# A change to a kernel

A Trainium2 kernel in raw Bass. Each change is traced through the code before it is run; then its result is given, and at the end why.

## The inputs

From the reference program:

~~~python
kernel_name = 'mk_xattn_ffn_d2_seqx_r8_46f43a'
~~~

The reference program's inputs, by name, type and shape:

~~~text
x: float32 [16, 256, 128]
ctx_1024: float32 [16, 1601, 128]
itok_BxS_0_7: int32 [16, 256]
itok_BxS_0_4092: int32 [16, 256]
L0_xattn_Wqj: float32 [128, 128]
L0_xattn_Wkj: float32 [128, 128]
L0_xattn_Wvj: float32 [128, 128]
L0_xattn_Wqi: float32 [128, 128]
L0_xattn_Wki: float32 [128, 128]
L0_xattn_Wvi: float32 [128, 128]
L0_xattn_Wout: float32 [128, 128]
L0_xattn_gain: float32 []
L0_xattn_council_weights: float32 [2]
L0_ffn_Wg: float32 [8, 128]
L0_ffn_bg: float32 [8]
L0_ffn_bias: float32 [8]
L0_ffn_W1: float32 [8, 512, 128]
L0_ffn_b1: float32 [8, 512]
L0_ffn_W2: float32 [8, 128, 512]
L0_ffn_b2: float32 [8, 128]
L0_ffn_Ws1: float32 [512, 128]
L0_ffn_bs1: float32 [512]
L0_ffn_Ws2: float32 [128, 512]
L0_ffn_bs2: float32 [128]
L1_xattn_Wq: float32 [128, 128]
L1_xattn_bq: float32 [128]
L1_xattn_Wk: float32 [128, 128]
L1_xattn_bk: float32 [128]
L1_xattn_Wv: float32 [128, 128]
L1_xattn_bv: float32 [128]
L1_xattn_Wo: float32 [128, 128]
L1_xattn_bo: float32 [128]
L1_ffn_Wm: float32 [128, 128]
L1_ffn_bm: float32 [128]
L1_ffn_expert_emb: float32 [16, 16]
L1_ffn_W1: float32 [16, 16, 64]
L1_ffn_b1: float32 [16, 64]
L1_ffn_W2: float32 [16, 64, 16]
L1_ffn_b2: float32 [16, 16]
L1_ffn_Wo: float32 [128, 128]
L1_ffn_bo: float32 [128]
~~~

## The kernel

This version passes the check below. Parts that the changes do not touch are left out, as marked.

~~~python
from contextlib import ExitStack
import numpy as np
import concourse.bass as bass
from concourse import mybir
F32 = mybir.dt.float32
F32R = mybir.dt.float32r
I32 = mybir.dt.int32
ALU = mybir.AluOpType
ACT = mybir.ActivationFunctionType
AX = mybir.AxisListType.X
P = 128
BATCH, SEQ, D = 16, 256, 128
CTX = 1601
TOKENS = BATCH * SEQ
TILES = TOKENS // P
BT = 4
# ... lines 17 to 25 left out
HEADS, DK = 16, 8
HG = 4
GROUPS = HEADS // HG
KT = -(-CTX // P)
CTXP = KT * P
QT = SEQ // P
SCORE_SCALE1 = 1.0 / float(np.sqrt(DK))
KCH = [(i, min(512, CTX - i)) for i in range(0, CTX, 512)]
# ... lines 34 to 36 left out
class Chain:
    def __init__(self, eng, sem):
        self.eng, self.sem, self.base, self.n = eng, sem, 0, 0
    def mark(self, ins):
        ins.then_inc(self.sem, 1)
        self.n += 1
        return ins
    def settle(self):
        self.eng.wait_ge(self.sem, self.base + self.n)
    def step(self, ins):
        self.mark(ins)
        self.settle()
        return ins
    def at(self, base):
        self.base, self.n = base, 0
def wait(eng, sem, value):
    if isinstance(value, int) and value <= 0:
        return
    eng.wait_ge(sem, value)
# ... lines 56 to 63 left out
        x_sb = top.enter_context(nc.sbuf_tensor("x_sb", [P, TILES, D], F32))
        ident = top.enter_context(nc.sbuf_tensor("ident", [P, P], F32))
# ... lines 66 to 76 left out
        def sb(name, shape):
            return ctx.enter_context(nc.sbuf_tensor(f"{tag}_{name}", shape, F32))
# ... lines 79 to 87 left out
    def take(self, nc, x_sb, t):
        nc.vector.bn_stats(self.stats[:, bass.ds(t, 1), :].rearrange("p a s -> p (a s)"),
                           x_sb[:, bass.ds(t, 1), :].rearrange("p a d -> p (a d)")).then_inc(self.taken, 1)
# ... lines 91 to 116 left out
        def sb(name, shape, dt=F32):
            return ctx.enter_context(nc.sbuf_tensor("A_" + name, shape, dt))
        def ps(name, shape):
            return ctx.enter_context(nc.psum_tensor("A_" + name, shape, F32))
        def sem(name):
            return ctx.enter_context(nc.semaphore("A_" + name))
        DOTS = BT * 2 * WIN
        wq = sb("wq", [P, 2, D])
        wk = sb("wk", [P, 2, D])
        wv = sb("wv", [P, 2, D])
# ... lines 127 to 142 left out
        xt = sb("xt", [P, 2, BT, P])
# ... lines 144 to 146 left out
        probs = sb("probs", [P, 2, WIN, TILES])
# ... lines 148 to 323 left out
                def add_to_stream(k, parity):
                    dve.wait_ge(s_o, k + 1)
                    to = x_sb[:, k * BT:(k + 1) * BT, :]
                    V.tensor_tensor(to, to, ps_o[parity][:], ALU.add).then_inc(s_x1, 1)
                    dve.wait_ge(s_x1, k + 1)
                    for t in range(k * BT, (k + 1) * BT):
                        norm_after.take(nc, x_sb, t)
# ... lines 331 to 406 left out
        def sb(name, shape):
            return ctx.enter_context(nc.sbuf_tensor("B_" + name, shape, F32))
        self.io = io
# ... lines 410 to 418 left out
        self.all = 16 * 7
    def start(self, sp):
        io, s_w = self.io, self.s_w
        for to, name in ((self.w_gate[:], "WgT"), (self.b_up[:], "b_up"), (self.b_down[:], "b_down"),
                         (self.w_up[:], "w_up")):
# ... lines 424 to 428 left out
def expert_layer(nc, io, x_sb, ident, norm, norm_after, loads, loads_after):
    with ExitStack() as ctx:
        def sb(name, shape, dt=F32):
            return ctx.enter_context(nc.sbuf_tensor("B_" + name, shape, dt))
        def ps(name, shape):
            return ctx.enter_context(nc.psum_tensor("B_" + name, shape, F32))
        def sem(name):
            return ctx.enter_context(nc.semaphore("B_" + name))
# ... lines 437 to 442 left out
        xt = sb("xt", [P, BT, P])
# ... lines 444 to 479 left out
        with nc.Block() as block:
# ... lines 481 to 579 left out
            def _(pool):
                for e in range(GROUPS0):
                    pool.wait_ge(s_w_hi, e + 1)
                    nc.gpsimd.tensor_tensor(w_up_lo[:, e, :], w_up[:, e, :], w_up_hi[:, e, :].bitcast(F32),
                                            ALU.subtract).then_inc(s_w_lo, 1)
            @block.vector
            def _(dve):
# ... lines 587 to 594 left out
                def normalize(k, parity):
                    wait(dve, s_tr, k - 1)
                    for i in range(BT):
                        norm.apply(nc, x_sb, k * BT + i, xn[:, parity, i, :]).then_inc(s_xn, 1)
                def scores(k):
                    dve.wait_ge(s_logit, k + 1)
                    chain.at(setup + STEPS * k)
                    for i in range(2):
                        src = ps_g[:, 0:BT * EXPERTS0].rearrange("p (i e) -> p i e", i=BT) if i == 0 else score[:]
                        ins = V.tensor_tensor(score[:], src, b_gate[:, i:i + 1, :].to_broadcast([P, BT, EXPERTS0]),
                                              ALU.add)
                        chain.step(ins) if i == 0 else ins.then_inc(s_z, 1)
                def gates(k, parity):
# ... lines 608 to 620 left out
                    V.tensor_tensor(gate[:, parity, :, 0:EXPERTS0], chosen[:, 0], score[:], ALU.mult).then_inc(s_gate, 1)
                    assert chain.n == STEPS - 1, chain.n
                    dve.wait_ge(s_gate, k + 1)
                STEPS = 1 + 5 * 2 + 1 + 1
                def split_inputs(k, parity):
                    dve.wait_ge(s_xt, k + 1)
                    V.tensor_copy(xt_hi[:, parity], xt[:]).then_inc(s_xt_hi, 1)
                    dve.wait_ge(s_xt_hi, k + 1)
                    V.tensor_tensor(xt_lo[:, parity], xt[:], xt_hi[:, parity].bitcast(F32),
                                    ALU.subtract).then_inc(s_parts, 1)
                def sums(k, parity, last, turn):
                    gates(k, parity)
                    for e in range(GROUPS0):
# ... lines 634 to 636 left out
                        if e == EXPERTS0:
                            V.tensor_tensor(acc[:], acc[:], ps_e[e % 2][:], ALU.add).then_inc(s_acc, BT)
                            dve.wait_ge(s_acc, BT * GROUPS0 * (k + 1))
                            to = x_sb[:, bass.ds(k * BT, BT), :]
                            V.tensor_tensor(to, to, acc[:], ALU.add).then_inc(s_x2, 1)
# ... lines 642 to 645 left out
                        for i in range(BT):
# ... lines 647 to 649 left out
                            else:
                                ins = V.scalar_tensor_tensor(acc[:, i, :], ps_e[e % 2][:, i, :], g, acc[:, i, :],
# ... lines 652 to 665 left out
class HeadAttentionLoads:
    def __init__(self, ctx, nc, io):
        def sb(name, shape):
            return ctx.enter_context(nc.sbuf_tensor("C_" + name, shape, F32))
        self.io = io
        self.weights = [sb(name, shape) for name, shape in (
# ... lines 672 to 688 stand in the diff
        for p in range(2):
            sp.dma_start(self.ctx_t[:, p, :], io["ctx_t"][p]).then_inc(self.s_ctx[p], 16)
def head_attention(nc, io, x_sb, ident, norm, norm_after, loads):
    EXP_LIMIT = 60.0
    PAIRS_KT = (KT - 1) // 2
    SPAN = 2 * PAIRS_KT + 1
    STEPS = 2 * SPAN
    UNITS = 2 * STEPS
    SRING = 3
# ... lines 698 to 703 stand in the diff
        def ps(name, shape):
            return ctx.enter_context(nc.psum_tensor("C_" + name, shape, F32))
# ... lines 706 to 721 stand in the diff
        xt = sb("xt", [P, QT, P])
        q_t = sb("q_t", [P, SEQ])
        q_hi = sb("q_hi", [P, SEQ], F32R)
        q_lo = sb("q_lo", [P, SEQ], F32R)
        q_bound = sb("q_bound", [P, SEQ])
# ... lines 727 to 734 stand in the diff
        den_t = sb("den_t", [P, GROUPS, SEQ])
# ... lines 736 to 742 stand in the diff
        s_q_split = sem("s_q_split")
        s_placed = [sem(f"s_placed{i}") for i in range(2)]
        s_xn = sem("s_xn")
        s_job = sem("s_job")
        s_job_done = sem("s_job_done")
        s_score = sem("s_score")
        s_exp = sem("s_exp")
        s_av = sem("s_av")
        s_o_read = sem("s_o_read")
# ... lines 752 to 784 stand in the diff
                return [(2 * pair, 2 * s), (2 * pair, 2 * s + 1)]
            if s == PAIRS_KT:
                return [(2 * pair, KT - 1), (2 * pair + 1, KT - 1)]
# ... lines 788 to 791 left out
        def bank_before(parity, n):
            at = n - 1
            while (bank(parity, at) if at >= 0 else bank(1 - parity, UNITS + at)) != bank(parity, n):
                at -= 1
# ... lines 796 to 812 stand in the diff
                    if not sums and parity == 0:
                        sp.wait_ge(s_blank, 1)
                    for g in range(GROUPS):
                        for product, part in enumerate((k_hi, k_hi, k_lo)):
                            sp.dma_start(keys[product::4, parity, g, 0:CTX].bitcast(F32),
                                         part[32 * g:32 * g + 32, 0:CTX].bitcast(F32)).then_inc(s_placed[parity], 16)
                    sp.wait_ge(s_q_split, p + 1)
                    for g in range(GROUPS):
                        for product, part in enumerate((q_hi, q_lo, q_hi)):
                            sp.dma_start(queries[product::4, parity, g, :].bitcast(F32),
# ... lines 823 to 845 stand in the diff
                def job(p, parity, turn, n, kind, arg):
                    wait(pe, s_job_done, NJ * p + n)
                    if kind == "turn":
                        pe.wait_ge(s_xn, QT * (p + 1))
# ... lines 850 to 897 stand in the diff
                    for i, (g, kt) in enumerate(cells(step)):
                        for j in range(HG):
                            rows = slice(32 * j, 32 * j + 32)
# ... lines 901 to 905 left out
                def weigh(k, parity, step):
                    pe.wait_ge(s_exp, UNITS * k + 2 * step + 2)
                    if step % SPAN == 0:
                        wait(pe, s_o_read, 2 * k + step // SPAN)
                    for i, (g, kt) in enumerate(cells(step)):
                        for j in range(HG):
                            m = T.matmul(ps_o[32 * j:32 * j + 2 * DK, g % 2, :], values[:, parity, kt, g * HG + j, :],
                                         probs[:, slot(parity, 2 * step + j // 2), j % 2, i, :],
                                         start=(kt == (0 if g % 2 == 0 else KT - 1)),
# ... lines 915 to 937 stand in the diff
                        if n >= LAG:
                            weigh(k, parity, n - LAG)
# ... lines 940 to 949 stand in the diff
                for n, (kind, arg) in enumerate(FIRST_JOBS[:BEFORE_SCORES]):
                    if kind == "turn":
                        pe.wait_ge(s_const, 2)
                    job(0, 0, 0, n, kind, arg)
                maxima(0, 0, 0, BEFORE_SCORES)
# ... lines 955 to 961 stand in the diff
                def exps(k, parity, last, turn):
                    for n in range(UNITS):
                        act.wait_ge(s_score, UNITS * k + n + 1)
                        wait(act, s_av, STEPS * k + (n - PRING) // 2 + 1)
# ... lines 966 to 968 left out
            @block.gpsimd
            def _(pool):
                G = nc.gpsimd
# ... lines 972 to 977 stand in the diff
                chain.step(G.memset(values[:, :, 0:KT - 1].rearrange("p a k h v -> p a (k h v)"), 1.0))
                chain.step(G.memset(values[:, :, KT - 1].rearrange("p a h v -> p a (h v)"), 0.0))
# ... lines 980 to 985 stand in the diff
                V = nc.vector
                rows = CTX - (KT - 1) * P
                chain.mark(V.memset(ps_o[:], 0.0))
                chain.mark(V.memset(den_t[:], 1.0))
                chain.mark(V.memset(ones[:], 1.0))
                def job(p, parity, turn, n, kind, arg):
                    first = isinstance(p, int) and p == 0
                    if kind == "turn":
                        for i in range(QT):
                            norm.apply(nc, x_sb, QT * p + i, xn[:, i, :]).then_inc(s_xn, 1)
                    dve.wait_ge(s_job, NJ * p + n + 1)
                    done = None
                    if kind == "turn":
                        done = V.tensor_copy(xt[:].rearrange("p i t -> p (i t)"), ps_p[:, 0:SEQ])
                    elif kind == "query":
                        chain.step(V.tensor_scalar(q_t[:], ps_p[:, 0:SEQ], bqk[:, 0:1], None, ALU.add))
                        chain.mark(V.tensor_copy(q_hi[:], q_t[:]))
                        chain.step(V.scalar_tensor_tensor(q_bound[:], q_t[:], -1.0, q_t[:], ALU.mult, ALU.max))
# ... lines 1004 to 1031 stand in the diff
                            bv[0:r, :].rearrange("p (h d) -> p h d", h=HEADS).unsqueeze(1).to_broadcast([r, n_kt, HEADS, DK]),
                            ALU.add)
                    elif kind == "bound":
                        chain.step(V.tensor_reduce(over[0:HEADS, 0:1], ps_p[0:HEADS, 0:SEQ], AX, ALU.max))
                        done = V.tensor_scalar(over[0:HEADS, 1:2], over[0:HEADS, 0:1], EXP_LIMIT / SCORE_SCALE1, None, ALU.is_gt)
                    else:
# ... lines 1038 to 1091 stand in the diff
                        if n in TAKE_AT:
                            if TAKE_AT[n] == 0:
                                take_o(k, parity, 0)
                            elif not first:
# ... lines 1096 to 1128 stand in the diff
            return ctx.enter_context(nc.sbuf_tensor("D_" + name, shape, dt))
        def ps(name, shape):
            return ctx.enter_context(nc.psum_tensor("D_" + name, shape, F32))
        def sem(name):
            return ctx.enter_context(nc.semaphore("D_" + name))
        HG1 = H1 // 2
        EG = 2
# ... lines 1136 to 1144 left out
        part = sb("part", [P, 1])
# ... lines 1146 to 1149 left out
        bo = sb("bo", [P, D])
# ... lines 1151 to 1154 left out
        xt = sb("xt", [P, BLOCK])
# ... lines 1156 to 1172 left out
        ps_p = ps("ps_p", [P, BLOCK])
# ... lines 1174 to 1181 left out
        s_job_done = sem("s_job_done")
# ... lines 1183 to 1190 left out
        s_place = sem("s_place")
# ... lines 1192 to 1212 left out
        def jobs(last):
            at = {**GATES, **({} if last else PREPARE)}
            return {u: (n, at[u]) for n, u in enumerate(sorted(at))}
        def jobs_before(k):
            return NPREP + (NPREP + NGATE) * k
        with nc.Block() as block:
# ... lines 1219 to 1377 left out
            def _(dve):
# ... lines 1379 to 1452 left out
                def gating(k, parity, v):
                    dve.wait_ge(s_down, QUADS * k + v + 1)
                    if v % EG == 0:
                        wait(dve, s_wo, HP * k + v // EG - 1)
                        to = gated[:, v // EG % 2]
                    else:
                        wait(dve, s_gated, HP * k + v // EG)
                        to = gated1[:]
                    V.scalar_tensor_tensor(to, ps_e[:], b_down[:, v % EG:v % EG + 1], gate[:, v % 2],
                                           ALU.add, ALU.mult).then_inc(s_read, 1)
                def add_to_stream(k):
                    dve.wait_ge(s_wo, HP * (k + 1))
                    to = x_sb[:, bass.ds(BT * k, BT), :]
                    V.tensor_tensor(to, to, ps_o[:], ALU.add).then_inc(s_dve_x, 1)
                def experts(k, parity, last, turn):
                    first = isinstance(k, int) and k == 0
                    at = jobs(last)
# ... lines 1470 to 1497 left out
                for n, u in enumerate(sorted(PREPARE)):
# ... lines 1499 to 1507 left out
                    if n == 2:
# ... lines 1509 to 1513 left out
                        V.scalar_tensor_tensor(both, both.bitcast(F32), part[:], flat, ALU.mult,
                                               ALU.add).then_inc(s_const, 1)
# ... lines 1516 to 1523 left out
    io = {n: nc.dram_tensor(n + "_dram", a.shape, mybir.dt.from_np(a.dtype), kind="ExternalInput").ap()
          for n, a in arrays.items()}
# ... lines 1526 to 1529 left out
def lay_out(inputs):
# ... lines 1531 to 1544 left out
    def get(name):
        return np.asarray(inputs[name])
# ... lines 1547 to 1557 left out
        a["L1_xattn_" + n] = c(get("L1_xattn_" + n))
    a["L1_xattn_bqk"] = c(np.stack([get("L1_xattn_bq"), get("L1_xattn_bk")], axis=1))
    a["L1_xattn_bv"], a["L1_xattn_bo"] = c(get("L1_xattn_bv")), c(get("L1_xattn_bo"))
# ... lines 1561 to 1575 stand in the diff
    a["L1_ffn_Wm"], a["L1_ffn_bm"] = c(get("L1_ffn_Wm")), c(get("L1_ffn_bm")[:, None])
    emb, emb_bd = get("L1_ffn_expert_emb"), blank((H1, HD1, H1, E1), f)
    w1, w_up = get("L1_ffn_W1").reshape(PAIRS, 2, HD1, I1), blank((2, 4, HD1, 2, PAIRS, 2, I1), f)
# ... lines 1579 to 1588 left out
        for product in range(4):
# ... lines 1590 to 1603 left out
~~~

## The check

Each version is built for the chip and then run in the instruction-level simulator with its race detector on. The run must end, and the outputs must be finite and agree with the reference within bounds. A version can fail by a data race, a semaphore race, a deadlock, NaN or inf, wrong values, a read of memory that it has not written, or a refusal by the build. The simulator fills memory that was never written with NaN and refuses most reads of bytes that still belong to an earlier tile.

## Change 1, to the kernel above

~~~diff
--- before.py
+++ after.py
@@ -672,17 +672,15 @@
             ("wq", [P, D]), ("wk", [P, D]), ("wv", [P, D]), ("wo", [P, GROUPS, D]), ("bqk", [P, 2]), ("bv", [P, D]),
             ("bo", [P, D]))]
         self.head_sum = sb("head_sum", [P, HEADS])
-        self.place_m = sb("place_m", [HEADS, GROUPS, P])
         self.ctx_t = sb("ctx_t", [P, 2, CTX])
         self.s_w = ctx.enter_context(nc.semaphore("C_s_w"))
-        self.all = 16 * 9
+        self.all = 16 * 8
         self.s_ctx = [ctx.enter_context(nc.semaphore(f"C_s_ctx{i}")) for i in range(2)]
     def start(self, sp):
         io, s_w = self.io, self.s_w
         wq, wk, wv, wo, bqk, bv, bo = self.weights
         for to, name in ((wq, "L1_xattn_Wq"), (wk, "L1_xattn_Wk"), (wv, "L1_xattn_Wv"), (wo, "L1_xattn_Wo_strips"),
-                         (bqk, "L1_xattn_bqk"), (self.head_sum, "head_sum"),
-                         (self.place_m, "place_m")):
+                         (bqk, "L1_xattn_bqk"), (self.head_sum, "head_sum")):
             sp.dma_start(to[:], io[name]).then_inc(s_w, 16)
         for to, name in ((bv, "bv"), (bo, "bo")):
             sp.dma_start(to[:], io["L1_xattn_" + name].partition_broadcast(P)).then_inc(s_w, 16)
@@ -698,6 +696,9 @@
     PRING = 8
     LAG = 2
     PLACE_DMAS = 2 * 3 * GROUPS + 1
+    KEY_AT = [(i, min(256, CTX - i)) for i in range(0, CTX, 256)]
+    TOP_CHUNKS = 4
+    TOP_STEP = (CTX - 512) // (TOP_CHUNKS - 1)
     with ExitStack() as ctx:
         def sb(name, shape, dt=F32):
             return ctx.enter_context(nc.sbuf_tensor("C_" + name, shape, dt))
@@ -706,16 +707,16 @@
         def sem(name):
             return ctx.enter_context(nc.semaphore("C_" + name))
         wq, wk, wv, wo, bqk, bv, bo = loads.weights
-        head_sum, place_m, ctx_t = loads.head_sum, loads.place_m, loads.ctx_t
+        head_sum, ctx_t = loads.head_sum, loads.ctx_t
         s_w, W_ALL, s_ctx = loads.s_w, loads.all, loads.s_ctx
         ones = sb("ones", [P, 1])
         blank = sb("blank", [32, GROUPS * SEQ], F32R)
-        place_m_r = sb("place_m_r", [HEADS, GROUPS, P], F32R)
-        place_r = sb("place_r", [P, 2, GROUPS, P], F32R)
+        stage = sb("stage", [P, HG, P], F32R)
         k_t = sb("k_t", [P, CTX])
         k_hi = sb("k_hi", [P, CTX], F32R)
         k_lo = sb("k_lo", [P, CTX], F32R)
         ends = sb("ends", [P, 4])
+        ends_part = sb("ends_part", [P, 2, len(KEY_AT)])
         keys = sb("keys", [P, 2, GROUPS, CTXP], F32R)
         values = sb("values", [P, 2, KT, HEADS, 2 * DK])
         xn = sb("xn", [P, QT, D])
@@ -727,8 +728,9 @@
         queries = sb("queries", [P, 2, GROUPS, SEQ], F32R)
         over = sb("over", [P, 2])
         flag = sb("flag", [1, 2], I32)
-        top_part = sb("top_part", [P, QT, HEADS, len(KCH)])
-        top_m = sb("top_m", [P, QT, HEADS])
+        top_part = sb("top_part", [P, GROUPS * QT * TOP_CHUNKS, HG])
+        top_m = sb("top_m", [P, GROUPS, QT, HG])
+        top_q = sb("top_q", [P, QT, HEADS])
         minus_m = sb("minus_m", [HEADS, SEQ], F32R)
         probs = sb("probs", [P, PRING, 2, 2, SEQ])
         o_t = sb("o_t", [P, 2, GROUPS, SEQ])
@@ -736,7 +738,9 @@
         ps_s = [ps(f"ps_s{i}", [P, 2, 2, SEQ]) for i in range(SRING)]
         ps_o = ps("ps_o", [P, 2, SEQ])
         ps_p = ps("ps_p", [P, 512])
-        s_place = sem("s_place")
+        s_zero = sem("s_zero")
+        s_minus = sem("s_minus")
+        s_lowered = [sem(f"s_lowered{i}") for i in range(2)]
         s_const = sem("s_const")
         s_blank = sem("s_blank")
         s_split = sem("s_split")
@@ -752,33 +756,33 @@
         s_den = sem("s_den")
         s_fin = sem("s_fin")
         s_fin_read = sem("s_fin_read")
+        s_fin_added = sem("s_fin_added")
+        s_inverted = sem("s_inverted")
+        s_divided = sem("s_divided")
         s_top = sem("s_top")
         s_top_read = sem("s_top_read")
         s_dve = sem("s_dve")
         s_pool = sem("s_pool")
-        s_dve_fin = sem("s_dve_fin")
+        s_stage = sem("s_stage")
         s_seen_pe = sem("s_seen_pe")
         s_seen_dve = sem("s_seen_dve")
-        JOBS = ([("key", i) for i in range(len(KCH))] + [("turn", 0), ("query", 0)]
-                + [("value", i) for i in range(0, KT, 4)] + [("bound", 0), ("count", 0)])
+        VALUES = range(0, KT, 2)
+        JOBS = ([("key", i) for i in range(len(KEY_AT))] + [("turn", 0), ("query", 0), ("bound", 0), ("count", 0)]
+                + [("value", i) for i in VALUES])
         FIRST_JOBS = sorted(JOBS, key=lambda job: (job[0] == "value"))
         BEFORE_SCORES = [kind for kind, _ in FIRST_JOBS].index("value")
         NJ = len(JOBS)
-        JOB_AT = dict(zip((3, 4, 5, 6, 11, 12, 13, 14, 15, 16, 19, 22), range(NJ)))
+        JOB_AT = {u: n for n, u in enumerate((*range(7), *range(8, 15), *range(19, 23)))}
         assert len(JOB_AT) == NJ
-        FIN_AT = {17: 0, 20: 1, 23: 2}
+        FIN_AT = {15: 0, 16: 1, 17: 2, 18: 3}
+        INVERT_AT = {10: 0, 11: 1, 12: 2, 13: 3}
+        ADD_AT = 19
+        FIN_AFTER = sum(1 for u in JOB_AT if u < min(FIN_AT))
         TAKE_AT = {LAG: 1, SPAN + LAG: 0}
-        MAXIMA_AT = STEPS - 2
-        TOPS = HEADS * QT * len(KCH)
-        TOP_FILLS = TOPS + 1 + GROUPS
-        TOP_READS = TOPS + 2 + GROUPS
-        def top_rounds():
-            n = 0
-            for h in range(HEADS):
-                for qt in range(QT):
-                    for i, (at, width) in enumerate(KCH):
-                        yield n, h, qt, i, at, width
-                        n += 1
+        MAXIMA_AT = 22
+        TOP_TURNS = GROUPS * QT
+        TOPS = TOP_TURNS * TOP_CHUNKS * HG
+        TOP_READS = TOPS + 3
         def cells(step):
             pair, s = divmod(step, SPAN)
             if s < PAIRS_KT:
@@ -796,17 +800,21 @@
             return at
         def slot(parity, n):
             return (n + parity * (UNITS % PRING)) % PRING
+        keys_flat = keys[:].rearrange("p a g c -> p (a g c)")
+        queries_flat = queries[:].rearrange("p a g q -> p (a g q)")
+        def key_at(parity, g, i):
+            return parity * GROUPS * CTXP + g * CTXP + i * TOP_STEP
+        def query_at(parity, turned):
+            return parity * GROUPS * SEQ + turned * P
         with nc.Block() as block:
             @block.sync
             def _(sp):
-                sp.dma_start(probs[:, 0].rearrange("p h k q -> p (h k q)"),
-                             io["place"].rearrange("p a g r -> p (a g r)")).then_inc(s_place, 16)
                 def move_sums(b, parity):
                     sp.wait_ge(s_o_read, 2 * (b + 1))
                     for j in range(HG):
                         sp.dma_start(den_t[32 * j:32 * j + DK, :, :],
                                      o_t[32 * j + DK:32 * j + 2 * DK, parity, :, :]).then_inc(s_den, 16)
-                def place(p, parity, load, sums=True):
+                def place(p, parity, turn, load, sums=True):
                     if sums:
                         move_sums(p - 2, parity)
                     sp.wait_ge(s_split, p + 1)
@@ -823,23 +831,30 @@
                                          part[32 * g:32 * g + 32, :].bitcast(F32)).then_inc(s_placed[parity], 16)
                     sp.dma_start(queries[3::4, parity, :, :].rearrange("p g q -> p (g q)").bitcast(F32),
                                  blank[:].bitcast(F32)).then_inc(s_placed[parity], 16)
+                    sp.wait_ge(s_placed[parity], 16 * PLACE_DMAS * (turn + 1))
+                    sp.wait_ge(s_minus, p + 1)
+                    for g in range(GROUPS):
+                        sp.dma_start(queries[3::32, parity, g, :].bitcast(F32),
+                                     minus_m[HG * g:HG * g + HG, :].bitcast(F32)).then_inc(s_lowered[parity], 16)
                     if load:
                         sp.wait_ge(s_job_done, NJ * (p + 1))
                         sp.dma_start(ctx_t[:, parity, :], io["ctx_t"][bass.ds(p + 2, 1)].rearrange(
                             "b p c -> p (b c)")).then_inc(s_ctx[parity], 16)
-                place(0, 0, True, False)
-                place(1, 1, True, False)
+                place(0, 0, 0, True, False)
+                place(1, 1, 0, True, False)
                 with sp.Fori(1, BATCH // 2 - 1) as i:
-                    place(2 * i, 0, True)
-                    place(2 * i + 1, 1, True)
-                place(BATCH - 2, 0, False)
-                place(BATCH - 1, 1, False)
+                    place(2 * i, 0, i, True)
+                    place(2 * i + 1, 1, i, True)
+                place(BATCH - 2, 0, BATCH // 2 - 1, False)
+                place(BATCH - 1, 1, BATCH // 2 - 1, False)
                 move_sums(BATCH - 2, 0)
                 move_sums(BATCH - 1, 1)
             def loaded(eng, parity, turn):
                 eng.wait_ge(s_ctx[parity], 16 * (turn + 1))
             def placed(eng, parity, turn):
                 eng.wait_ge(s_placed[parity], 16 * PLACE_DMAS * (turn + 1))
+            def lowered(eng, parity, turn):
+                eng.wait_ge(s_lowered[parity], 16 * GROUPS * (turn + 1))
             @block.tensor
             def _(pe):
                 T = nc.tensor
@@ -850,48 +865,50 @@
                         for i in range(QT):
                             m = T.transpose(ps_p[:, i * P:(i + 1) * P], xn[:, i, :], ident[:])
                     elif kind == "query":
-                        m = T.matmul(ps_p[:, 0:SEQ], wq[:], xt[:].rearrange("p i t -> p (i t)"), start=True, stop=True)
+                        for j in range(HG):
+                            cols = slice(32 * j, 32 * j + 32)
+                            m = T.matmul(ps_p[cols, 0:SEQ], wq[:, cols], xt[:].rearrange("p i t -> p (i t)"),
+                                         start=True, stop=True)
                     elif kind == "key":
                         if arg == 0:
                             loaded(pe, parity, turn)
-                        at, width = KCH[arg]
-                        m = T.matmul(ps_p[:, 0:width], wk[:], ctx_t[:, parity, at:at + width], start=True, stop=True)
+                        at, width = KEY_AT[arg]
+                        for j in range(HG):
+                            cols = slice(32 * j, 32 * j + 32)
+                            m = T.matmul(ps_p[cols, 0:width], wk[:, cols], ctx_t[:, parity, at:at + width],
+                                         start=True, stop=True)
                     elif kind == "value":
-                        for kt in range(arg, min(arg + 4, KT)):
+                        for kt in range(arg, min(arg + 2, KT)):
                             rows = min(P, CTX - kt * P)
-                            m = T.matmul(ps_p[0:rows, (kt - arg) * D:(kt - arg + 1) * D],
-                                         ctx_t[:, parity, kt * P:kt * P + rows], wv[:], start=True, stop=True)
+                            for r in range(0, rows, 32):
+                                to = min(r + 32, rows)
+                                m = T.matmul(ps_p[r:to, (kt - arg) * D:(kt - arg + 1) * D],
+                                             ctx_t[:, parity, kt * P + r:kt * P + to], wv[:], start=True, stop=True)
                     elif kind == "bound":
                         m = T.matmul(ps_p[0:HEADS, 0:SEQ], head_sum[:], q_bound[:], start=True, stop=True)
                     else:
                         m = T.matmul(ps_p[0:1, 0:1], over[:, 1:2], ones[:], start=True, stop=True)
                     m.then_inc(s_job, 1)
+                pe.sem_inc(s_top, 1)
                 def maxima(p, parity, turn, prepared=NJ):
                     pe.wait_ge(s_job_done, NJ * p + prepared)
                     pe.sem_inc(s_seen_pe, 1)
                     wide = pe.value_load(flag[0:1, parity:parity + 1], min_val=0, max_val=HEADS)
                     with pe.If(wide > 0):
-                        placed(pe, parity, turn)
-                        for n, h, qt, i, at, width in top_rounds():
-                            wait(pe, s_top_read, TOP_READS * p + n)
-                            g, j = divmod(h, HG)
-                            rows = slice(32 * j, 32 * j + 32)
-                            T.matmul(ps_p[:, 0:width + width % 2],
-                                     queries[rows, parity, g, qt * P:(qt + 1) * P],
-                                     keys[rows, parity, g, at:at + width + width % 2],
-                                     start=True, stop=True).then_inc(s_top, 1)
-                        pe.wait_ge(s_top_read, TOP_READS * p + TOPS + 1)
+                        with pe.Fori(0, TOP_TURNS) as turned:
+                            pe.wait_ge(s_stage, HG * (TOP_TURNS * p + turned + 1))
+                            with pe.Fori(0, TOP_CHUNKS) as i:
+                                for j in range(HG):
+                                    pe.wait_ge(s_top_read, TOP_READS * p + HG * (TOP_CHUNKS * turned + i) + j + 1)
+                                    T.matmul(ps_p[:, 0:512], stage[:, j, :],
+                                             keys_flat[:, bass.ds(key_at(parity, turned // QT, i), 512)],
+                                             start=True, stop=True).then_inc(s_top, 1)
+                        pe.wait_ge(s_top_read, TOP_READS * p + TOPS + 3)
                         for qt in range(QT):
-                            m = T.transpose(ps_p[0:HEADS, qt * P:(qt + 1) * P], top_m[:, qt, :], ident[:])
+                            m = T.transpose(ps_p[0:HEADS, qt * P:(qt + 1) * P], top_q[:, qt, :], ident[:])
                         m.then_inc(s_top, 1)
-                        for g in range(GROUPS):
-                            pe.wait_ge(s_top_read, TOP_READS * p + TOPS + 2 + g)
-                            T.matmul(ps_p[:, 0:SEQ], place_r[:, 0, g, :], q_hi[:], start=True, stop=False)
-                            T.matmul(ps_p[:, 0:SEQ], place_r[:, 1, g, :], q_lo[:], start=False, stop=False)
-                            T.matmul(ps_p[:, 0:SEQ], place_m_r[:, g, :], minus_m[:], start=False,
-                                     stop=True).then_inc(s_top, 1)
                     with pe.Else():
-                        pe.sem_inc(s_top, TOP_FILLS)
+                        pe.sem_inc(s_top, TOPS + 1)
                 def scores(k, parity, step):
                     before = max(bank_before(parity, 2 * step + i) for i in range(2))
                     wait(pe, s_exp, UNITS * k + before + 1)
@@ -915,23 +932,30 @@
                                          stop=(kt == (KT - 1 if g % 2 == 0 else KT - 2)))
                     m.then_inc(s_av, 1)
                     return m
-                def finish(b, parity, jobs_before):
-                    pe.wait_ge(s_fin_read, 3 * b + 2)
-                    pe.wait_ge(s_job_done, jobs_before)
-                    for qt in range(QT):
-                        for g in range(GROUPS):
-                            m = T.matmul(ps_p[:, qt * D:(qt + 1) * D], o_t[:, parity, g, qt * P:(qt + 1) * P],
+                def finish(b, parity, jobs_before, piece):
+                    if piece < 2:
+                        pe.wait_ge(s_divided, 2 * b + piece + 1)
+                    if piece == 0:
+                        pe.wait_ge(s_job_done, jobs_before)
+                    qt, half = divmod(piece, 2)
+                    for g in (2 * half, 2 * half + 1):
+                        for j in range(HG):
+                            cols = slice(32 * j, 32 * j + 32)
+                            m = T.matmul(ps_p[cols, qt * D:(qt + 1) * D],
+                                         o_t[:, parity, g, qt * P + 32 * j:qt * P + 32 * j + 32],
                                          wo[:, g, :], start=(g == 0), stop=(g == GROUPS - 1))
-                    m.then_inc(s_fin, 1)
+                    if piece == 3:
+                        m.then_inc(s_fin, 1)
                 def attend(k, parity, last, turn):
                     first = isinstance(k, int) and k == 0
                     for n in range(STEPS):
                         if n == 0:
                             pe.wait_ge(s_job_done, BEFORE_SCORES if first else NJ * (k + 1))
-                            pe.wait_ge(s_top_read, TOP_READS * (k + 1))
+                            pe.wait_ge(s_top_read, TOP_READS * (k + 1) + 1)
                             placed(pe, parity, turn)
+                            lowered(pe, parity, turn)
                         scores(k, parity, n)
-                        if first and n == LAG - 1:
+                        if first and n == 0:
                             for v in range(BEFORE_SCORES, NJ):
                                 job(0, 0, 0, v, *FIRST_JOBS[v])
                             pe.wait_ge(s_job_done, NJ)
@@ -940,10 +964,11 @@
                         elif not first:
                             weigh(k - 1, 1 - parity, STEPS - LAG + n)
                         if n in JOB_AT and not last:
+                            if n == ADD_AT and not first:
+                                pe.wait_ge(s_fin_read, k)
                             job(k + 1, 1 - parity, turn + parity, JOB_AT[n], *JOBS[JOB_AT[n]])
-                        if FIN_AT.get(n) == 2 and not first:
-                            finish(k - 1, 1 - parity, NJ * (k + (1 if last else 2)))
-                            pe.wait_ge(s_fin_read, 3 * k)
+                        if n in FIN_AT and not first:
+                            finish(k - 1, 1 - parity, NJ * (k + 1) + (0 if last else FIN_AFTER), FIN_AT[n])
                         if n == MAXIMA_AT and not last:
                             maxima(k + 1, 1 - parity, turn + parity)
                 pe.wait_ge(s_w, W_ALL)
@@ -955,7 +980,8 @@
                 rounds(pe, BATCH, attend)
                 for n in range(STEPS - LAG, STEPS):
                     weigh(BATCH - 1, 1, n)
-                finish(BATCH - 1, 1, NJ * BATCH)
+                for piece in range(4):
+                    finish(BATCH - 1, 1, NJ * BATCH, piece)
             @block.scalar
             def _(act):
                 norm.root(nc, act)
@@ -972,6 +998,7 @@
                 chain = Chain(pool, s_pool)
                 chain.step(G.memset(blank[:].bitcast(F32), 0.0))
                 chain.step(G.memset(queries[:].bitcast(F32), 0.0))
+                chain.step(G.memset(stage[:].bitcast(F32), 0.0))
                 chain.step(G.memset(keys[:, :, :, CTX:].bitcast(F32), 0.0))
                 chain.step(G.memset(keys[:, :, :, 0:CTX].bitcast(F32), 1.0))
                 pool.sem_inc(s_blank, 1)
@@ -980,6 +1007,15 @@
                 for parity in range(2):
                     chain.step(G.memset(values[0:CTX - (KT - 1) * P, parity, KT - 1, :, DK:], 1.0))
                 pool.sem_inc(s_const, 1)
+                def multiply(b, parity):
+                    for pair in range(2):
+                        half = slice(2 * pair, 2 * pair + 2)
+                        pool.wait_ge(s_inverted, GROUPS * b + 2 * pair + 2)
+                        G.tensor_tensor(o_t[:, parity, half, :], o_t[:, parity, half, :], den_t[:, half, :],
+                                        ALU.mult).then_inc(s_divided, 1)
+                with pool.Fori(0, BATCH // 2) as i:
+                    multiply(2 * i, 0)
+                    multiply(2 * i + 1, 1)
             @block.vector
             def _(dve):
                 chain = Chain(dve, s_dve)
@@ -1004,28 +1040,15 @@
                         V.tensor_tensor(q_lo[:], q_t[:], q_hi[:].bitcast(F32), ALU.subtract).then_inc(s_q_split, 1)
                         done = V.tensor_scalar(q_bound[:], q_bound[:], ends[:, 3:4], None, ALU.mult)
                     elif kind == "key":
-                        at, width = KCH[arg]
-                        evac = V.tensor_scalar(k_t[:, at:at + width], ps_p[:, 0:width], bqk[:, 1:2], None, ALU.add)
-                        done = evac
-                        if arg == len(KCH) - 1:
-                            done = None
-                            evac.then_inc(s_job_done, 1)
-                            dve.wait_ge(s_job_done, NJ * p + n + 1)
-                            k = k_t[:, 0:CTX]
-                            chain.mark(V.tensor_reduce(ends[:, 0:1], k, AX, ALU.max))
-                            chain.step(V.tensor_reduce(ends[:, 1:2], k, AX, ALU.min))
-                            chain.mark(V.tensor_tensor(ends[:, 2:3], ends[:, 0:1], ends[:, 1:2], ALU.add))
-                            chain.step(V.tensor_tensor(ends[:, 3:4], ends[:, 0:1], ends[:, 1:2], ALU.subtract))
-                            chain.step(V.tensor_scalar(ends[:, 2:4], ends[:, 2:4], 0.5, None, ALU.mult))
-                            chain.step(V.tensor_scalar(k, k, ends[:, 2:3], None, ALU.subtract))
-                            if not first:
-                                placed(dve, 1 - parity, turn - 1 + parity)
-                            chain.step(V.tensor_copy(k_hi[:, 0:CTX], k))
-                            V.tensor_tensor(k_lo[:, 0:CTX], k, k_hi[:, 0:CTX].bitcast(F32),
-                                            ALU.subtract).then_inc(s_split, 1)
+                        at, width = KEY_AT[arg]
+                        k = k_t[:, at:at + width]
+                        V.tensor_scalar(k, ps_p[:, 0:width], bqk[:, 1:2], None, ALU.add).then_inc(s_job_done, 1)
+                        dve.wait_ge(s_job_done, NJ * p + n + 1)
+                        chain.mark(V.tensor_reduce(ends_part[:, 0, arg:arg + 1], k, AX, ALU.max))
+                        chain.mark(V.tensor_reduce(ends_part[:, 1, arg:arg + 1], k, AX, ALU.min))
                     elif kind == "value":
-                        n_kt = min(arg + 4, KT) - arg
-                        r = P if n_kt == 4 else rows
+                        n_kt = min(arg + 2, KT) - arg
+                        r = P if n_kt == 2 else rows
                         done = V.tensor_tensor(
                             values[0:r, parity, arg:arg + n_kt, :, 0:DK],
                             ps_p[0:r, 0:n_kt * D].rearrange("p (k h d) -> p k h d", k=n_kt, h=HEADS),
@@ -1038,54 +1061,82 @@
                         done = V.tensor_copy(flag[0:1, parity:parity + 1], ps_p[0:1, 0:1])
                     if done is not None:
                         done.then_inc(s_job_done, 1)
-                JOB_STEPS = 3 + 7 + 1
+                def split_keys(parity, turn, first):
+                    chain.settle()
+                    chain.mark(V.tensor_reduce(ends[:, 0:1], ends_part[:, 0, :], AX, ALU.max))
+                    chain.step(V.tensor_reduce(ends[:, 1:2], ends_part[:, 1, :], AX, ALU.min))
+                    chain.mark(V.tensor_tensor(ends[:, 2:3], ends[:, 0:1], ends[:, 1:2], ALU.add))
+                    chain.step(V.tensor_tensor(ends[:, 3:4], ends[:, 0:1], ends[:, 1:2], ALU.subtract))
+                    chain.step(V.tensor_scalar(ends[:, 2:4], ends[:, 2:4], 0.5, None, ALU.mult))
+                    if not first:
+                        placed(dve, 1 - parity, turn - 1 + parity)
+                    chain.step(V.tensor_scalar(k_hi[:], k_t[:], ends[:, 2:3], None, ALU.subtract))
+                    V.scalar_tensor_tensor(k_lo[:], k_t[:], ends[:, 2:3], k_hi[:].bitcast(F32),
+                                           ALU.subtract, ALU.subtract).then_inc(s_split, 1)
+                JOB_STEPS = 3 + 2 * len(KEY_AT) + 6 + 1
                 def prepare(p, parity, turn, n):
                     if n == 0:
                         chain.at(setup + JOB_STEPS * p)
                     job(p, parity, turn, n, *JOBS[n])
+                    if n == len(KEY_AT) - 1:
+                        split_keys(parity, turn, False)
                     if n == NJ - 1:
                         assert chain.n == JOB_STEPS, chain.n
-                def maxima(p, parity, prepared=NJ):
+                dve.sem_inc(s_top_read, 1)
+                def maxima(p, parity, turn, prepared=NJ):
+                    if not (isinstance(p, int) and p == 0):
+                        lowered(dve, 1 - parity, turn - 1 + parity)
+                    V.memset(minus_m[:].bitcast(F32), 0.0).then_inc(s_zero, 1)
+                    dve.wait_ge(s_zero, p + 1)
                     dve.wait_ge(s_job_done, NJ * p + prepared)
                     dve.sem_inc(s_seen_dve, 1)
                     wide = dve.value_load(flag[0:1, parity:parity + 1], min_val=0, max_val=HEADS)
                     with dve.If(wide > 0):
-                        for n, h, qt, i, at, width in top_rounds():
-                            dve.wait_ge(s_top, TOP_FILLS * p + n + 1)
-                            V.tensor_reduce(top_part[:, qt, h, i:i + 1], ps_p[:, 0:width], AX,
-                                            ALU.max).then_inc(s_top_read, 1)
-                        dve.wait_ge(s_top_read, TOP_READS * p + TOPS)
-                        V.tensor_reduce(top_m[:], top_part[:], AX, ALU.max, negate=True).then_inc(s_top_read, 1)
-                        dve.wait_ge(s_top, TOP_FILLS * p + TOPS + 1)
+                        placed(dve, parity, turn)
+                        with dve.Fori(0, TOP_TURNS) as turned:
+                            dve.wait_ge(s_top, (TOPS + 1) * p + HG * TOP_CHUNKS * turned + 1)
+                            for j in range(HG):
+                                rows = slice(32 * j, 32 * j + 32)
+                                V.tensor_copy(stage[rows, j, :], queries_flat[rows, bass.ds(query_at(parity, turned), P)].bitcast(
+                                    F32)).then_inc(s_stage, 1)
+                            with dve.Fori(0, TOP_CHUNKS) as i:
+                                for j in range(HG):
+                                    dve.wait_ge(s_top, (TOPS + 1) * p + HG * (TOP_CHUNKS * turned + i) + j + 2)
+                                    V.tensor_reduce(top_part[:, bass.ds(TOP_CHUNKS * turned + i, 1), j],
+                                                    ps_p[:, 0:512], AX, ALU.max).then_inc(s_top_read, 1)
+                        dve.wait_ge(s_top_read, TOP_READS * p + TOPS + 1)
+                        V.tensor_reduce(top_m[:].rearrange("p g q j -> p (g q) j"),
+                                        top_part[:].rearrange("p (t i) j -> p t j i", i=TOP_CHUNKS), AX, ALU.max,
+                                        negate=True).then_inc(s_top_read, 1)
+                        dve.wait_ge(s_top_read, TOP_READS * p + TOPS + 2)
+                        V.tensor_copy(top_q[:].rearrange("p q (g j) -> p q g j", g=GROUPS),
+                                      top_m[:].rearrange("p g q j -> p q g j")).then_inc(s_top_read, 1)
+                        dve.wait_ge(s_top, (TOPS + 1) * (p + 1) + 1)
                         V.tensor_copy(minus_m[:], ps_p[0:HEADS, 0:SEQ]).then_inc(s_top_read, 1)
-                        for g in range(GROUPS):
-                            dve.wait_ge(s_top, TOP_FILLS * p + TOPS + 2 + g)
-                            V.tensor_copy(queries[:, parity, g, :], ps_p[:, 0:SEQ]).then_inc(s_top_read, 1)
+                        dve.wait_ge(s_top_read, TOP_READS * (p + 1) + 1)
                     with dve.Else():
+                        dve.sem_inc(s_stage, HG * TOP_TURNS)
                         dve.sem_inc(s_top_read, TOP_READS)
+                    dve.sem_inc(s_minus, 1)
                 def take_o(b, parity, pair):
                     dve.wait_ge(s_av, STEPS * b + SPAN * (pair + 1))
                     if pair == 0:
                         wait(dve, s_fin, b - 1)
                     V.tensor_copy(o_t[:, parity, 2 * pair:2 * pair + 2, :], ps_o[:]).then_inc(s_o_read, 1)
-                def finish(b, parity, step):
-                    if step < 2:
-                        dve.wait_ge(s_den, 16 * HG * (b + 1))
-                        half = slice(2 * step, 2 * step + 2)
-                        den = den_t[:, half, :].rearrange("p g q -> p (g q)")
-                        fin.step(V.reciprocal(den, den))
-                        V.tensor_tensor(o_t[:, parity, half, :], o_t[:, parity, half, :], den_t[:, half, :],
-                                        ALU.mult).then_inc(s_fin_read, 1)
-                    else:
-                        dve.wait_ge(s_fin, b + 1)
-                        to = x_sb[:, bass.ds(QT * b, QT), :]
-                        fin.step(V.tensor_tensor(to, to, ps_p[:].rearrange("p (i d) -> p i d", i=BT)[:, 0:QT, :], ALU.add))
-                        V.tensor_tensor(to, to, bo[:].unsqueeze(1).to_broadcast([P, QT, D]),
-                                        ALU.add).then_inc(s_fin_read, 1)
-                        dve.wait_ge(s_fin_read, 3 * b + 3)
-                        for i in range(QT):
-                            norm_after.take(nc, x_sb, QT * b + i)
-                fin = Chain(dve, s_dve_fin)
+                def invert(b, g):
+                    dve.wait_ge(s_den, 16 * HG * (b + 1))
+                    V.reciprocal(den_t[:, g, :], den_t[:, g, :]).then_inc(s_inverted, 1)
+                def add_to_stream(b):
+                    dve.wait_ge(s_fin, b + 1)
+                    to = x_sb[:, bass.ds(QT * b, QT), :]
+                    V.tensor_tensor(to, to, ps_p[:].rearrange("p (i d) -> p i d", i=BT)[:, 0:QT, :],
+                                    ALU.add).then_inc(s_fin_read, 1)
+                    dve.wait_ge(s_fin_read, b + 1)
+                    V.tensor_tensor(to, to, bo[:].unsqueeze(1).to_broadcast([P, QT, D]),
+                                    ALU.add).then_inc(s_fin_added, 1)
+                    dve.wait_ge(s_fin_added, b + 1)
+                    for i in range(QT):
+                        norm_after.take(nc, x_sb, QT * b + i)
                 def attend(k, parity, last, turn):
                     first = isinstance(k, int) and k == 0
                     for n in range(STEPS):
@@ -1096,33 +1147,30 @@
                                 take_o(k - 1, 1 - parity, 1)
                         if n in JOB_AT and not last:
                             prepare(k + 1, 1 - parity, turn + parity, JOB_AT[n])
-                        if n in FIN_AT and not first:
-                            fin.at(3 * (k - 1) + FIN_AT[n])
-                            finish(k - 1, 1 - parity, FIN_AT[n])
+                        if n in INVERT_AT and not first:
+                            invert(k - 1, INVERT_AT[n])
+                        if n == ADD_AT and not first:
+                            add_to_stream(k - 1)
                         if n == MAXIMA_AT and not last:
-                            maxima(k + 1, 1 - parity)
+                            maxima(k + 1, 1 - parity, turn + parity)
                 dve.wait_ge(s_w, W_ALL)
-                for n in range(len(KCH)):
+                for n in range(len(KEY_AT)):
                     job(0, 0, 0, n, *FIRST_JOBS[n])
+                split_keys(0, 0, True)
                 norm.statistics(nc, dve, chain)
-                dve.wait_ge(s_place, 16)
-                chain.mark(V.tensor_copy(place_m_r[:], place_m[:]))
-                chain.step(V.tensor_copy(place_r[:].rearrange("p a g r -> p (a g r)"),
-                                         probs[:, 0].rearrange("p h k q -> p (h k q)")))
                 V.memset(over[:], 0.0).then_inc(s_const, 1)
                 dve.wait_ge(s_const, 2)
-                for n in range(len(KCH), BEFORE_SCORES):
+                for n in range(len(KEY_AT), BEFORE_SCORES):
                     job(0, 0, 0, n, *FIRST_JOBS[n])
                 setup = chain.n - JOB_STEPS
-                maxima(0, 0, BEFORE_SCORES)
+                maxima(0, 0, 0, BEFORE_SCORES)
                 for n in range(BEFORE_SCORES, NJ):
                     job(0, 0, 0, n, *FIRST_JOBS[n])
                 rounds(dve, BATCH, attend)
                 take_o(BATCH - 1, 1, 1)
-                for step in range(3):
-                    fin.at(3 * (BATCH - 1) + step)
-                    finish(BATCH - 1, 1, step)
-                dve.wait_ge(s_fin_read, 3 * BATCH)
+                for g in range(GROUPS):
+                    invert(BATCH - 1, g)
+                add_to_stream(BATCH - 1)
 def head_experts(nc, io, x_sb, ident, norm):
     with ExitStack() as ctx:
         def sb(name, shape, dt=F32):
@@ -1561,15 +1609,6 @@
     strips = np.zeros((HG, 32, GROUPS, D), np.float32)
     strips[:, 0:DK] = get("L1_xattn_Wo").reshape(GROUPS, HG, DK, D).transpose(1, 2, 0, 3)
     a["L1_xattn_Wo_strips"] = strips.reshape(P, GROUPS, D)
-    place = np.zeros((P, 2, GROUPS, P), np.float32)
-    place_m = np.zeros((HEADS, GROUPS, P), np.float32)
-    for h in range(HEADS):
-        g, j = divmod(h, HG)
-        place_m[h, g, 32 * j + 3] = 1
-        for d in range(DK):
-            for product, part in enumerate((0, 1, 0)):
-                place[h * DK + d, part, g, 32 * j + 4 * d + product] = 1
-    a["place"], a["place_m"] = place, place_m
     a["head_sum"] = np.repeat(np.eye(HEADS, dtype=np.float32), DK, axis=0)
     blank = np.zeros
     f = np.float32
~~~

### Trace

1. The hunks in order.
- Loads: `place_m` goes and `self.all` becomes 16 * 8.
- Constants: `KEY_AT`, `TOP_CHUNKS` and `TOP_STEP` arrive.
- Buffers: `place_m_r` and `place_r` go; `stage`, `ends_part` and `top_q` arrive; `top_part` and `top_m` are reshaped.
- Semaphores: `s_place` and `s_dve_fin` go; `s_zero`, `s_minus`, `s_lowered`, `s_fin_added`, `s_inverted`, `s_divided` and `s_stage` arrive.
- Schedule: `JOBS`, `JOB_AT`, `FIN_AT`, `INVERT_AT`, `ADD_AT` and `MAXIMA_AT` change.
- Sync: `place` gains DMAs from `minus_m` into `queries[3::32]`.
- TensorE: jobs are cut into 32-column tiles, `maxima` gets dynamic loops, and `finish` comes in four pieces on `ps_p`.
- GpSimd: a memset of `stage`, and `multiply` on `o_t`.
- VectorE: `split_keys`, a new `maxima`, `invert`, `add_to_stream`, and a new `attend` order.
- Host: `place` and `place_m` go.

2. Loads and space. The starts are seven less `place_m`, so six, plus `bv` and `bo`: eight DMAs of 16, which is `16 * 8`. In bytes per partition, `place_m` 2048, `place_m_r` 2048 and `place_r` 4096 leave. `stage` 2048, `top_q` 128 and `ends_part` 56 arrive, and `top_part` stays at 512. Space shrinks.

3. Constants. CTX = 1601 gives KT = 13, PAIRS_KT = 6, SPAN = 13, STEPS = 26, UNITS = 52. `KEY_AT` has 7 entries, the last (1536, 65). `TOP_STEP` = 1089 // 3 = 363, so the chunks start at 0, 363, 726, 1089 and the last ends at exactly 1601. `JOBS` is keys 0-6, turn 7, query 8, bound 9, count 10, values 11-17, so NJ = 18. `JOB_AT` maps 0-6 to 0-6, 8-14 to 7-13, 19-22 to 14-17: 18 entries, and the assert holds. `FIN_AFTER` = 14.

4. Chain count. Do the marks match `JOB_STEPS = 3 + 2 * len(KEY_AT) + 6 + 1` = 24? Query makes 3, keys 14, `split_keys` 6, bound 1: 24. `split_keys` opens with `chain.settle()`, so `ends_part` is complete before it is reduced.

5. Column tiles. The last value tile has 65 rows: r = 0, 32, 64, with the last piece 64:65, output on partition 64. Each output starts at a multiple of 32. For `finish`, column tile j writes partitions 32j to 32j+31 from tokens `qt * P + 32 * j`. Within a quadrant, the start flag at g = 0 opens columns of one `qt`, and all four g finish before the next `qt` clears the bits. The accumulation is sound.

6. Lowering DMAs. `queries[3::32, parity, g, :]` is partitions 3, 35, 67, 99, receiving `minus_m` rows 4g to 4g+3, so head 4g+j lands at 32j+3. They follow `sp.wait_ge(s_placed[parity], ...)`, so the blank write to the same rows is done, and `s_minus`, which VectorE raises after waiting on `s_zero` or on the last `s_top_read`. The next memset of `minus_m` waits for `lowered` of the earlier p: p = 1 uses (0, 0), p = 2 uses (1, 0). Closed.

7. `maxima` counts. `s_top_read` and `s_top` start at 1. TOPS = 8 * 4 * 4 = 128, TOP_READS = 131. The first matmul waits for `s_top_read` 1, met at once, and for `s_stage` 4; the first stage copy waits for `s_top` 1. The first reduce waits for `s_top` 2. The last matmul raises `s_top` to 129, the transposes to 130, and the copy waits for 129 * 1 + 1 = 130. Else branches add 129, 131 and 32, the same totals. `stage` is zeroed by GpSimd; the copies also need `placed`, whose DMAs follow `s_blank`, raised after that memset.

8. Division. `invert` waits for `s_den`; GpSimd `multiply` waits for `s_inverted` 4b+2 and 4b+4; TensorE pieces 0 and 1 wait for `s_divided` 2b+1 and 2b+2. For b = 0 in round 1: `take_o(0, 0, 1)` at n = 2 lets sync move the sums, inverts at 10-13, pieces at 15-18. GpSimd touches only SBUF here.

9. Use of the single bank `ps_p` around n = 15-19. Piece 0 waits for `s_job_done` NJ * (k+1) + 14; at k = 1 that is 50, all jobs through n = 14 drained. Pieces 1-3 follow, and piece 3 raises `s_fin`. The result must be read before job 14 overwrites the bank. TensorE at n = 19 does so with:
`if n == ADD_AT and not first:` / `pe.wait_ge(s_fin_read, k)` / `job(k + 1, ...)`.
The bank is therefore guarded; what raises `s_fin_read`?

10. The only printed increment is in VectorE's `add_to_stream`: `ALU.add).then_inc(s_fin_read, 1)`. VectorE's `attend` at one n runs in this order: `take_o`, then `if n in JOB_AT and not last: prepare(...)`, then `invert`, then `if n == ADD_AT and not first: add_to_stream(k - 1)`. n = 19 lies in both `JOB_AT` and `ADD_AT`. Does `prepare` block? Job 14 is ("value", 6), and `job` has `dve.wait_ge(s_job, NJ * p + n + 1)` before its read of `ps_p`.

11. Real numbers at k = 1, n = 19, p = 2. VectorE is in `prepare(2, 0, ..., 14)` and waits for `s_job` >= 36 + 14 + 1 = 51. TensorE has issued jobs up to 13, so `s_job` is 50. TensorE waits for `s_fin_read` >= 1 before the matmuls that would raise it to 51. `s_fin_read` is 0, because `add_to_stream(0)` stands after `prepare` in VectorE's stream. Each engine's instruction stream is its own and its sequencer takes waits in program order, so VectorE cannot reach `add_to_stream` and TensorE cannot reach the job. The two wait on each other.

12. Could something release it? Round 0 is exempt through `first`, so the kernel gets past it; k = 1 is neither first nor last. Scalar and GpSimd never touch `s_fin_read` or `s_job` in the printed lines, and `rounds` is left out but calls the same `attend`. `s_fin` is already raised by piece 3 at n = 18, so the missing part is only VectorE's order within n = 19. In the old code the reading finish came at n = 23, with no job at that step. Nothing breaks the cycle.

13. Anything earlier? At start TensorE issues `scores(0, 0, 0)`, then value jobs 11-17, which VectorE runs before `rounds`. Sync in `place(1)` waits for `s_minus` 2, raised at round 0 n = 22, whose jobs use context loaded at the start. `place(0)` loads the next context after `s_job_done` 18. Round 0 proceeds. The Trainium skill does not say whether the odd start 363 matters for an F32R moving operand; 4-byte alignment holds.

14. Weighing: the cycle at round 1, step 19 is certain on every schedule and independent of the data. No earlier race or build refusal was found. The forecast is a hang, with TensorE waiting on `s_fin_read` and VectorE on `s_job`.

Verdict before the run: it deadlocks (chance of passing: 3 in 100).

### Result

The version deadlocked.

~~~text
DeadlockException: Deadlock detected!
simulate(): machine quiescent with 7 timeline(s) still parked — deadlock:
  Core 0: DVE waits for PE, PE waits for DVE.
  The program has branches, so an instruction said to be still to come may never run.
  Core 0: DVE is stuck at I-9444 (TensorTensor, kernel.py:1052): C_s_job (Sem177) is 50 and must be >= 51. PE I-5581 (Matmult, kernel.py:878) adds 1 on each pass of its loop, and PE is stuck in that loop at I-6150; 35 more instructions would add to it.
  Core 0: PE is stuck at I-6150 (EventSemaphore, just before kernel.py:885): C_s_fin_read (Sem185) is 0 and must be >= 1. DVE I-9446 (TensorTensor, kernel.py:1132) would add 1, but comes 2 instructions after I-9444, where DVE is stuck; 3 more instructions would add to it.
  Core 0: PL is stuck at I-8819 (TensorTensor, kernel.py:1014): C_s_inverted (Sem187) is 4 and must be >= 6. DVE I-9411 (Reciprocal, kernel.py:1128) adds 1 on each pass of its loop, and DVE is stuck in that loop at I-9444; 15 more instructions would add to it.
  Core 0: ACT is stuck at I-8231 (RegisterAlu, just before kernel.py:992): C_s_score (Sem179) is 92 and must be >= 93. PE I-5556 (Matmult, kernel.py:918) adds 1 on each pass of its loop, and PE is stuck in that loop at I-6150; 155 more instructions would add to it.
  Core 0: SP is stuck at I-4548 (DMACopy, kernel.py:837): C_s_minus (Sem167) is 2 and must be >= 3. DVE I-9639 (EventSemaphore, just before kernel.py:1045) would add 1, but comes 64 instructions after I-9444, where DVE is stuck; 1 more instruction would add to it.
~~~

## Trying a fix

Steps 10 and 11 found this cycle: DVE holds at `C_s_job` 50 of 51, PE at `C_s_fin_read` 0 of 1. The repair has VectorE call `add_to_stream` before `prepare` at step 19, keeping TensorE's guard on `ps_p`. No other printed step shows this inversion.

~~~diff
--- before.py
+++ after.py
@@ -1146,10 +1146,10 @@
                             elif not first:
                                 take_o(k - 1, 1 - parity, 1)
+                        if n == ADD_AT and not first:
+                            add_to_stream(k - 1)
                         if n in JOB_AT and not last:
                             prepare(k + 1, 1 - parity, turn + parity, JOB_AT[n])
                         if n in INVERT_AT and not first:
                             invert(k - 1, INVERT_AT[n])
-                        if n == ADD_AT and not first:
-                            add_to_stream(k - 1)
                         if n == MAXIMA_AT and not last:
                             maxima(k + 1, 1 - parity, turn + parity)
~~~

`add_to_stream(k - 1)` needs only `s_fin` k, which piece 3 raises at n = 18, before TensorE waits. It then raises `s_fin_read` to k, and job 14 can run. No count or space total changes, and the last round still performs the add. The remaining risk is a fault in rounds 2 to 15 or in the closing `finish` that the deadlock hid; the waits on `s_divided`, `s_den` and `s_lowered` balance there, so a pass is likely. Chance of passing: 87 in 100.

The patched version passed the check.

The pass confirms that the two waits no longer block each other and that no fault hidden behind them fails the check; the patched version was not run on a chip. The patch cures the fault. It adds no wait and changes only the order of two calls within one hunk. TensorE already held job 14 until the first add had read `ps_p`, so no workable overlap is given up.

## Why change 1 failed

A wait cannot be met by an instruction queued behind it on a blocked engine. The rule comes from the code and the message. Before the change, VectorE's reading part of `finish` stood at step 23, which was no key of `JOB_AT`, so no job's wait stood ahead of it in that step. A chip would hang too, since the Trainium skill's page on debugging hangs lists unsatisfiable semaphore waits as a cause (not run).

The trace in hindsight. Steps 10 and 11 decided it, by setting VectorE's order within n = 19 against TensorE's wait. Step 12 leaned on the unprinted `rounds` only to say that it calls the same `attend`, and the message confirms the pair. The parked values fit too: `C_s_score` at 92 is 52 + 2 * 20, and `C_s_minus` at 2 means that the maxima of p = 0 and p = 1 had run. Step 13 doubted the odd start 363. The Trainium skill's page on SBUF asks that an operand start at a multiple of its element size, and 363 four-byte elements do. The patched version keeps that start, held in a loop register, and it builds. The lines that use it stand under `pe.If(wide > 0)`, and nothing printed shows whether the run took that branch.

To carry over. When a shared buffer, such as a PSUM bank, is handed from one use to the next, list each engine's waits and increments in program order for every step number that appears in two schedules, and check that an engine which both releases the buffer and waits for its next use has the release ahead of that wait.
